# A change to a kernel

A Trainium2 kernel in raw Bass. Each change is traced through the code before it is run; then its result is given, and at the end why.

## The inputs

The reference program's inputs, by name, type and shape:

~~~text
x: float32 [3125, 256]
src: int32 [100000]
dst: int32 [100000]
edge_weight: float32 [100000]
L0_gnn_W: float32 [2, 256, 256]
L0_gnn_attn_l: float32 [2, 256]
L0_gnn_attn_r: float32 [2, 256]
L0_gnn_bias: float32 [2, 256]
L0_ffn_Wg: float32 [256, 8]
L0_ffn_bg: float32 [8]
L0_ffn_W1: float32 [8, 256, 512]
L0_ffn_b1: float32 [8, 512]
L0_ffn_W2: float32 [8, 512, 256]
L0_ffn_b2: float32 [8, 256]
L1_ffn_W_gat: float32 [256, 16]
L1_ffn_att_src: float32 [4, 4]
L1_ffn_att_dst: float32 [4, 4]
L1_ffn_b_gat: float32 [16]
L1_ffn_ln_gamma: float32 [16]
L1_ffn_ln_beta: float32 [16]
L1_ffn_W1: float32 [4, 256, 512]
L1_ffn_b1: float32 [4, 512]
L1_ffn_W2: float32 [4, 512, 256]
L1_ffn_b2: float32 [4, 256]
L1_ffn_edge_index: int32 [2, 65536]
L2_gnn_W_nb: float32 [256, 256]
L2_gnn_b_nb: float32 [256]
L2_gnn_W_self: float32 [256, 256]
L2_gnn_b_self: float32 [256]
L2_ffn_router_w1: float32 [256, 128]
L2_ffn_router_b1: float32 [128]
L2_ffn_router_w2: float32 [128, 6]
L2_ffn_router_b2: float32 [6]
L2_ffn_expert_w1: float32 [6, 256, 256]
L2_ffn_expert_b1: float32 [6, 256]
L2_ffn_expert_w2: float32 [6, 256, 256]
L2_ffn_expert_b2: float32 [6, 256]
L2_ffn_expert_w3: float32 [6, 256, 256]
L2_ffn_expert_b3: float32 [6, 256]
L3_gnn_W: float32 [256, 8, 32]
L3_gnn_att_src: float32 [8, 32]
L3_gnn_att_dst: float32 [8, 32]
L3_gnn_bias: float32 [256]
L3_ffn_router_w: float32 [8, 256]
L3_ffn_w1: float32 [8, 256, 256]
L3_ffn_b1: float32 [8, 256]
L3_ffn_w2: float32 [8, 256, 256]
L3_ffn_b2: float32 [8, 256]
~~~

## The kernel

This version passes the check below. Parts that the changes do not touch are left out, as marked.

~~~python
from contextlib import ExitStack, contextmanager
import concourse.bass as bass
from concourse import mybir
ALU = mybir.AluOpType
ACT = mybir.ActivationFunctionType
F32 = mybir.dt.float32
I32 = mybir.dt.int32
BF16 = mybir.dt.bfloat16
U32 = mybir.dt.uint32
AX = mybir.AxisListType.X
P = 128
D = 256
KT = D // P
LN_EPS = 1e-5
SLOPE = 0.2
U = 5
# ... lines 17 to 21 left out
HALO = 64
# ... lines 23 to 37 left out
    def sb(self, name, shape, dt=F32):
        return self.stack.enter_context(self.nc.sbuf_tensor(f"{self.name}_{name}", shape, dt))
    def sem(self, name):
        s = self.nc.alloc_semaphore(f"{self.name}_{name}")
        self.sems.append(s)
        return s
# ... lines 44 to 54 left out
        sb = lambda n, shape: stack.enter_context(nc.sbuf_tensor(f"{name}_{n}", shape, F32))
# ... lines 56 to 68 left out
        self.eng, self.sem, self.n = eng, sem, 0
# ... lines 70 to 73 left out
    def add(self, ins):
        self.n += 1
        ins.then_inc(self.sem, 1)
    def join(self):
        self.eng.wait_ge(self.sem, self.n)
# ... lines 79 to 81 left out
def when(eng, c, sem, value):
    eng.wait_ge(sem, value)
    eng.sem_inc(c.passed, 1)
# ... lines 85 to 102 left out
        self.keys = nc.dram_tensor(f"{tag}_keys", (1, P * c.NT), F32, kind="Internal").ap()
        self.ranked = nc.dram_tensor(f"{tag}_ranked", (P * c.NT, 4), I32, kind="Internal").ap()
    def allot(self, st, NT):
        sb = lambda n, shape, dt=F32: st.sb(f"{self.tag}_{n}", shape, dt)
        sem = lambda n: st.sem(f"{self.tag}_{n}")
# ... lines 108 to 111 left out
        self.info, self.mine = sb("info", [P, NT, 4], I32), sb("mine", [P, NT, 4], I32)
# ... lines 113 to 120 left out
        self.at, self.at_i = sb("at", [P, NT]), sb("at_i", [P, NT], I32)
# ... lines 122 to 131 left out
        self.asked, self.filled, self.emptied = (sem(n) for n in ("asked", "filled", "emptied"))
# ... lines 133 to 135 left out
def build_graphs(nc, c, m, g, weight, weights_main, wide_row, setting, x):
    NT = c.NT
    HALF = 7
    FLIP = (2, 7)
    F, FG = m.F, g.F
# ... lines 141 to 143 left out
    first, second = (nc.dram_tensor(f"main_{n}", (P * F + HALO, 2), I32, kind="Internal").ap() for n in ("first", "second"))
    ranks = nc.dram_tensor("gate_ranks", (P * NT, 1), I32, kind="Internal").ap()
    with stage(nc, "graphs") as st:
        sb, sem = st.sb, st.sem
# ... lines 148 to 162 left out
        ordered, apart, descents = (sb(n, [P, 1]) for n in ("ordered", "apart", "descents"))
# ... lines 164 to 191 left out
        ps = c.psum
# ... lines 193 to 765 left out
def prepare(nc, c, name, src, weights, width, norm=True, bias=None, attend=None, transposed=False,
            hidden=None, rows=None, own=None, xn_rows=False, scores=None, neighbours=None, keep_xt=False, add=False, ready=None, lead=False, place=None, kept_rows=None, keep_xn=False, row_bias=None, rectify=False, plus=None, xn_to=None, ahead=None, extremes=None):
    NB = c.NT // U
    H = attend[0] if attend else 0
# ... lines 770 to 776 left out
    with stage(nc, name) as st:
        sb, sem = st.sb, st.sem
# ... lines 779 to 781 left out
        xt = sb("xt", [P, 2, U, D]) if not keep_xt else None
        out_rows = sb("rows", [P, c.NT, row_width]) if rows is not None and kept_rows is None else None
# ... lines 784 to 794 left out
        chain_sem, loaded, weighed, flipped_w = (sem(n) for n in ("chain", "loaded", "weighed", "flipped_w"))
        varied, rooted, normed, flipped, turned = (sem(n) for n in ("varied", "rooted", "normed", "flipped", "turned"))
        multiplied, taken, evacuated = (sem(n) for n in ("multiplied", "taken", "evacuated"))
        stored, spread, hidden_in, hidden_out = (sem(n) for n in ("stored", "spread", "hidden_in", "hidden_out"))
        warmed, warm = sb("warmed", [P, 1]), sem("warm")
        ps = c.psum
# ... lines 801 to 1044 left out
def count_neighbours(nc, c, name, table, base_row, counts):
    PAIRS, HI, SUBS = (c.NT + 1) // 2, c.NT, 8
# ... lines 1047 to 1053 left out
    with stage(nc, name) as st:
        sb, sem = st.sb, st.sem
# ... lines 1056 to 1063 left out
        base_f, size = sb("base_f", [1, c.NT + 1]), sb("size", [1, 2 * (PAIRS + 1)])
# ... lines 1065 to 1067 left out
        chain_sem, sized, spread, known = (sem(n) for n in ("chain", "sized", "spread", "known"))
        idx_in, taken, listed, flipped, copied = (sem(n) for n in ("idx_in", "taken", "listed", "flipped", "copied"))
        marked, used, emptied = ([sem(f"{n}_{a}") for a in "ab"] for n in ("marked", "used", "emptied"))
# ... lines 1071 to 1073 left out
        ps = c.psum
# ... lines 1075 to 1095 left out
        with nc.Block() as block:
# ... lines 1097 to 1138 left out
            def _(act):
                def copy(q):
                    when(act, c, flipped, q + 1)
                    act.activation(turned[:, bass.ds((q % 2) * (2 * P), 2 * P)], ps[:, 4, 0:2 * P], ACT.Copy).then_inc(copied, 1)
                def evict(i, s):
# ... lines 1144 to 1146 left out
                    act.activation(out, ps[:, 2 * a:2 * a + 2, 0:J * HI].rearrange("p t (d h) -> p t h d", h=HI), ACT.Copy).then_inc(emptied[a], 1)
# ... lines 1148 to 1158 left out
                with act.Fori(0, trips_n) as e:
                    when(act, c, flipped_x, e + 1)
                    act.activation(turned[:, 0:2 * P], ps[:, 4, 0:2 * P], ACT.Copy).then_inc(copied_x, 1)
            @block.tensor
            def _(pe):
# ... lines 1164 to 1166 left out
                pe.matmul(ps[:, 6, 0:(PAIRS + 1) * 3], c.ones[0:1, :], wide[:, :, :].rearrange("o i k -> o (i k)"), start=True, stop=True).then_inc(spread, 1)
# ... lines 1168 to 1193 left out
                for a in range(2):
                    pe.wait_ge(emptied[a], PAIRS * HALF + 1)
# ... lines 1196 to 1203 left out
            def _(dve):
                ch = Chain(dve, chain_sem)
                for a in range(2):
                    dve.sem_inc(emptied[a], 1)
# ... lines 1208 to 1220 left out
                dve.wait_ge(spread, 1)
# ... lines 1222 to 1275 left out
                with dve.Fori(0, trips_n) as e:
# ... lines 1277 to 1298 left out
                        ch.restart()
                    dve.sem_inc(added_x, 1)
# ... lines 1301 to 1307 stand in the diff
    NG = (c.NT + G - 1) // G
    LAST, COLS = c.NT - (NG - 1) * G, NG * G
# ... lines 1310 to 1312 left out
    assert HI == Q * QH and COLS == c.NT + 1
    with stage(nc, name) as st:
        sb, sem = st.sb, st.sem
# ... lines 1316 to 1322 stand in the diff
        upper, lower, top = (sb(n, [P, 1]) for n in ("upper", "lower", "top"))
        er, z, m, self_w, self_low = (sb(n, [P, COLS]) for n in ("er", "z", "m", "self_w", "self_low"))
        factors = sb("factors", [P, 6, COLS])
        den, ref = sb("den", [P, COLS]), sb("ref", [P, COLS])
        has, now, rden = (sb(n, [P, G]) for n in ("has", "now", "rden"))
        fade, mix = sb("fade", [P, 2, G]), sb("mix", [P, 2, G])
        warmed, warm = sb("warmed", [P, 1]), sem("warm")
# ... lines 1330 to 1338 stand in the diff
        own = own_rows[:, :].rearrange("p (t w) -> p t w", w=RW)
        half = lambda n: bass.ds(n % 2, 1)
        chunk = lambda q: w[:, q * QH:(q + 1) * QH, :].rearrange("p h d -> p (h d)")
# ... lines 1342 to 1349 stand in the diff
        def bands_of(eng):
            eng.wait_ge(known, 1)
            return eng.value_load(bands_i[0:1, 0:1], min_val=1, max_val=1 << 16)
        with nc.Block() as block:
            @block.sync
            def _(sp):
# ... lines 1356 to 1359 left out
                sp.dma_start(all_rows[:, 0:whole, :], rows[0:whole * P, :].rearrange("(t p) w -> p t w", p=P)).then_inc(loaded, 16)
                sp.dma_start(all_rows[0:c.N - whole * P, whole, :], rows[whole * P:c.N, :]).then_inc(loaded, 16)
                for q in range(Q):
                    sp.sem_inc(counts_in[q], 16)
                bands = bands_of(sp)
                with sp.Fori(0, bands) as b:
                    with sp.Fori(0, NG) as g:
                        for q in range(Q):
                            when(sp, c, weighed, (b * NG + g) * Q + (q + 1))
                            when(sp, c, counts_in[q], (b * NG + g) * 16 + 16)
                            sp.dma_start(held_of(b * NG + g, q),
                                         counts[bass.ds(g * P, P), q * (QH * W):(q + 1) * (QH * W)]).then_inc(counts_in[q], 16)
            @block.gpsimd
# ... lines 1373 to 1409 stand in the diff
                    act.activation(fade[:, :, :], fade[:, :, :], ACT.Exp).then_inc(scaled, 1)
                def older(b, g, size):
                    when(act, c, factored, b * NG + g + 1)
                    for k in range(size):
# ... lines 1414 to 1429 stand in the diff
                    for k in range(2):
                        when(act, c, apart, b * 2 + k + 1)
                        part = factors[:, 2:6, :] if k == 0 else factors[:, 0:2, :]
# ... lines 1433 to 1440 stand in the diff
                        group(b, g)
                    group(b, NG - 1, last=True)
                    fades(b, NG - 1)
                    older(b, NG - 1, LAST)
# ... lines 1445 to 1462 stand in the diff
                        when(pe, c, finished, n + 1)
                    when(pe, c, weighed, n * Q + (q + 1) + 2 * Q)
# ... lines 1465 to 1490 stand in the diff
                    group(b, NG - 1, last=True)
            @block.vector
            def _(dve):
                ch = Chain(dve, chain_sem)
                dve.memset(warmed[:, :], 0.0).then_inc(warm, 1)
                ch.add(dve.memset(all_rows[:, whole, :], 0.0))
                ch(dve.memset(all_el[:, whole:whole + 1], 0.0))
                dve.sem_inc(cleared, 1)
                dve.sem_inc(weighed, 2 * Q)
                dve.sem_inc(joined, 2)
# ... lines 1501 to 1529 left out
                if clear:
                    dve.wait_ge(emptied, 1)
                bands = dve.value_load(bands_i[0:1, 0:1], min_val=1, max_val=1 << 16)
                def within(flags, distance):
                    ch(dve.tensor_scalar(flags, distance, upper[:, :], None, ALU.is_le))
                    ch.add(dve.scalar_tensor_tensor(flags, distance, lower[:, :], flags, ALU.is_gt, ALU.mult))
                def arguments(b):
# ... lines 1537 to 1539 left out
                    ch.add(dve.tensor_scalar(factors[:, B, :], z[:, :], KEPT, 0.0, ALU.mult, ALU.min))
                    ch.add(dve.tensor_scalar(factors[:, DD, :], z[:, :], -KEPT, 0.0, ALU.mult, ALU.min))
                    ch(dve.tensor_scalar(factors[:, SA, :], own_far[:, :], upper[:, :], 0.0, ALU.subtract, ALU.min))
                    ch(dve.tensor_scalar(factors[:, SC, :], factors[:, SA, :], SLOPE, None, ALU.mult))
                    dve.sem_inc(apart, 1)
                    within(own_inside[:, :], own_far[:, :])
                    when(dve, c, raised, b * 2 + 1)
                    ch.add(dve.tensor_tensor(self_w[:, :], factors[:, SA, :], factors[:, B, :], ALU.mult))
# ... lines 1548 to 1554 stand in the diff
                    ch(dve.tensor_scalar(factors[:, C, :], factors[:, A, :], SLOPE, None, ALU.mult))
                    dve.sem_inc(apart, 1)
                    within(inside[:, :], far[:, :])
                    when(dve, c, raised, b * 2 + 2)
# ... lines 1559 to 1565 stand in the diff
                        dve.tensor_tensor(chunk(q), chunk(q), low_of(n * Q + q), ALU.max).then_inc(joined, 1)
                        return
# ... lines 1568 to 1574 stand in the diff
                    when(dve, c, joined, n * Q + (q + 3))
                    when(dve, c, counts_in[q], n * 16 + 32)
                    dve.tensor_tensor(chunk(q), chunk(q), held_of(n, q), ALU.mult).then_inc(weighed, 1)
                def compare(b, g, size):
# ... lines 1579 to 1586 stand in the diff
                    ch(dve.tensor_tensor(fade[:, 1, 0:size], m[:, mine], now_, ALU.subtract))
                    ch.add(dve.tensor_scalar(fade[:, :, :], fade[:, :, :], 0.0, None, ALU.min))
                    ch(dve.tensor_copy(ref[:, mine], now_))
                    dve.sem_inc(lowered, 1)
                def factor(b, g, size):
                    n = b * NG + g
# ... lines 1593 to 1625 stand in the diff
                    weigh(b, g, 4)
                with dve.Fori(0, bands) as b:
                    ch.restart()
                    arguments(b)
                    group(b, 0, first=True)
# ... lines 1631 to 1634 left out
                    compare(b, NG - 1, LAST)
                    factor(b, NG - 1, LAST)
                    blend(b, NG - 1, LAST)
# ... lines 1638 to 1641 left out
def attend_features(nc, c, name, counts, base_row, rows, own, neighbours, ends, out):
    HI, G, Q = c.NT, 2, 5
    QH, W = HI // Q, G * P
    NG = (c.NT + G - 1) // G
# ... lines 1646 to 1648 left out
    state = nc.dram_tensor(f"{name}_state", (NG * G * P, ST), F32, kind="Internal").ap()
    with stage(nc, name) as st:
        sb, sem = st.sb, st.sem
# ... lines 1652 to 1657 left out
        diag = dist[:, 0:1, :].rearrange("p o (k n) -> p (o k) n", n=P)
# ... lines 1659 to 1661 left out
        levels, level, turnover, cut = (sb(n, [P, k]) for n, k in (("levels", 1), ("level", 1), ("turnover", 1), ("cut", 2)))
        seen, mine = sb("seen", [P, 2, G, ST]), sb("mine", [P, 2, G, D])
        top, scale, whole_sum, has = sb("top", [P, G, D]), sb("scale", [P, G, D]), sb("sums", [P, G, 2 * D]), sb("has", [P, G, D])
# ... lines 1665 to 1669 left out
        ended, flipped, gapped, gap_flipped, squared, spread = (sem(n) for n in ("ended", "flipped", "gapped", "gap_flipped", "squared", "spread"))
        deep, deepened = sem("deep"), sem("deepened")
        apart, raised, ready, multiplied = (sem(n) for n in ("apart", "raised", "ready", "multiplied"))
        leading, high_part, rest, mid_part, cast, chosen = (sem(n) for n in ("leading", "high_part", "rest", "mid_part", "cast", "chosen"))
        seen_in, lowered, scaled, finished, stored = (sem(n) for n in ("seen_in", "lowered", "scaled", "finished", "stored"))
        ps = c.psum
        def bands_of(eng):
            eng.wait_ge(known, 1)
            return eng.value_load(bands_i[0:1, 0:1], min_val=1, max_val=1 << 16)
# ... lines 1679 to 1685 left out
        with nc.Block() as block:
            @block.sync
            def _(sp):
                def rows_back(q):
                    last = min((q + 1) * QH, whole)
                    for k, target in enumerate((score_rows, feature_rows)):
                        sp.dma_start(target[:, q * QH:last, :],
                                     rows[q * QH * P:last * P, k * D:(k + 1) * D].rearrange("(t p) w -> p t w", p=P)).then_inc(rows_in[q], 16)
# ... lines 1694 to 1701 left out
                bands = bands_of(sp)
                with sp.Fori(0, bands) as b:
                    def loads(b, g, n):
                        for q in range(Q):
                            n = (b * NG + g) * Q + q
                            when(sp, c, cast, n + 1)
                            sp.dma_start(stage_of(n), counts[bass.ds(g * P, P), q * (QH * W):(q + 1) * (QH * W)]).then_inc(counts_in[q], 16)
# ... lines 1709 to 1715 left out
            def _(pool):
                pool.wait_ge(begun, 16)
                pool.sem_inc(finished, 2)
                bands = bands_of(pool)
# ... lines 1720 to 1731 left out
            def _(act):
# ... lines 1733 to 1735 left out
                bands = bands_of(act)
                with act.Fori(0, bands) as b:
                    def parts(q):
                        span = slice(q * QH, (q + 1) * QH)
                        when(act, c, leading, b * Q + (q + 1))
                        act.activation(table[:, 0, span, :], whole_rows[:, :, :], ACT.Copy).then_inc(high_part, 1)
                        when(act, c, rest, b * Q + (q + 1))
                        act.activation(table[:, 1, span, :], whole_rows[:, :, :], ACT.Copy).then_inc(mid_part, 1)
                        if q + 1 < Q:
                            when(act, c, apart, b * Q + (q + 2))
                            act.activation(dist[:, :, :], dist[:, :, :], ACT.Exp).then_inc(raised, 1)
                    def counted(g, q):
                        n = (b * NG + g) * Q + q
                        when(act, c, counts_in[q], (b * NG + g) * 16 + 16)
                        act.activation(stage_of(n), stage_of(n), ACT.Relu, scale=-1.0, bias=cut[:, 0:1]).then_inc(chosen, 1)
                        when(act, c, multiplied, n + 1)
                        when(act, c, chosen, n + 1)
                        act.activation(count[:, q * QH:(q + 1) * QH, :].rearrange("p h d -> p (h d)"), stage_of(n), ACT.Relu,
                                       scale=-1.0, bias=cut[:, 1:2]).then_inc(cast, 1)
                    when(act, c, apart, b * Q + 1)
                    act.activation(dist[:, :, :], dist[:, :, :], ACT.Exp).then_inc(raised, 1)
# ... lines 1757 to 1759 left out
                    def group(b, g, n):
# ... lines 1761 to 1765 left out
                        act.activation(scale[:, 0:n, :], scale[:, 0:n, :], ACT.Exp).then_inc(scaled, 1)
# ... lines 1767 to 1776 left out
            def _(pe):
                pe.sem_inc(multiplied, Q)
                pe.wait_ge(deep, 1)
                pe.matmul(ps[:, 7, 0:1], c.ones[0:1, :], deepest[:, 1:2], start=True, stop=True).then_inc(deepened, 1)
# ... lines 1781 to 1786 left out
                pe.transpose(ps[0:1, 5, 0:P], gap[:, 0:1], c.ident[:, :]).then_inc(gap_flipped, 1)
                pe.wait_ge(squared, 1)
                pe.matmul(ps[:, 6, 0:D], c.ones[:, :], diag[:, :, :].rearrange("p k n -> p (k n)"), start=True, stop=True).then_inc(spread, 1)
                bands = bands_of(pe)
                with pe.Fori(0, bands) as b:
                    def products(b, g, n):
                        for q in range(Q):
# ... lines 1794 to 1804 left out
                            ins.then_inc(multiplied, 1)
                    groups(pe, b, products)
            @block.vector
            def _(dve):
# ... lines 1809 to 1849 left out
                dve.wait_ge(spread, 1)
# ... lines 1851 to 1857 left out
                bands = dve.value_load(bands_i[0:1, 0:1], min_val=1, max_val=1 << 16)
                over = lambda tile, n: tile.unsqueeze(1).broadcast_to([P, n, D])
                with dve.Fori(0, bands) as b:
                    ch.restart()
                    def differences(q):
                        mine = score_rows[:, q * QH:(q + 1) * QH, :]
# ... lines 1864 to 1938 left out
def attend_heads_beside_experts(nc, c, name, table, base_row, rows, H, bias, tiny, router, w_in, b_in, w_out, b_out, out):
    DH = D // H
    VW = H * (DH + 1)
    RW = D + H
    E, HT = w_in.shape[0], w_in.shape[2] // P
    G = 4
    SIZES = (1,) + (G,) * ((c.NT - 1) // G)
# ... lines 1946 to 1948 left out
    with stage(nc, name) as st:
        sb, sem = st.sb, st.sem
# ... lines 1951 to 1962 left out
        xt = sb("xt", [P, G, KT, P])
# ... lines 1964 to 1974 left out
        ps = c.psum
# ... lines 1976 to 1978 left out
        def tiles(eng, tile, step):
# ... lines 1980 to 1993 left out
            last = len(SIZES) - 1
# ... lines 1995 to 2002 left out
        with nc.Block() as block:
# ... lines 2004 to 2150 left out
            def _(dve):
# ... lines 2152 to 2161 left out
                spread = lambda ap, n: ap.unsqueeze(2).broadcast_to([P, H, n])
# ... lines 2163 to 2292 left out
def attend_beside_experts(nc, c, name, table, base_row, step_rows, rows, own_rows, bias, tiny, place, agg, ahead, y):
    H, DH = 4, 4
    VW = H * DH
    RW = VW + 2 * H
    E, HT = ahead.E, ahead.HT
    C = U
# ... lines 2299 to 2304 left out
    by_gate = nc.dram_tensor(f"{name}_by_gate", (c.NT * P, VW), F32, kind="Internal").ap()
    with stage(nc, name) as st:
        sb, sem = st.sb, st.sem
# ... lines 2308 to 2327 left out
        shifted, weighed, closed, kept, placed = (sem(n) for n in ("shifted", "weighed", "closed", "kept", "placed"))
        product, hidden, used, emptied, y_out = (sem(n) for n in ("product", "hidden", "used", "emptied", "y_out"))
        ps = c.psum
        xt = c.xt[:, :].rearrange("p (t k n) -> p t k n", k=KT, n=P)
# ... lines 2332 to 2566 left out
def combine(nc, c, name, y, E):
    C = U
# ... lines 2569 to 2571 left out
        sb, sem = st.sb, st.sem
# ... lines 2573 to 2605 left out
class WeightRows:
    def __init__(self, st, c, setting, t, room=ENTRY):
        sb = st.sb
# ... lines 2609 to 2612 left out
        self.at, self.at_i = sb("set_at", [P, 1]), sb("set_at_i", [P, 1], I32)
# ... lines 2614 to 2617 left out
        self.last = setting.entries.shape[0] - 1
# ... lines 2619 to 2629 left out
    def clear(self, dve, ch):
        c, t, at, at_i = self.c, self.t, self.at, self.at_i
# ... lines 2632 to 2688 left out
def gate(nc, c, name, E, mode, agg=None, gamma=None, beta=None):
    NT = c.NT
    with stage(nc, name) as st:
        sb, sem = st.sb, st.sem
# ... lines 2693 to 2695 left out
        if agg is not None:
            W = 16
# ... lines 2698 to 2703 left out
        with nc.Block() as block:
# ... lines 2705 to 2710 left out
            def _(dve):
                ch = Chain(dve, chain_sem)
                if agg is not None:
                    a3 = agg[:, :].rearrange("p (t w) -> p t w", w=16)
                    sp16 = lambda ap: ap.unsqueeze(2).broadcast_to([P, NT, 16])
                    across = lambda ap: ap.unsqueeze(1).broadcast_to([P, NT, 16])
# ... lines 2717 to 2787 left out
def route_experts(nc, c, name, E, two_softmax, func, layers, routed, done, setting=None):
    inner, (w_last, b_last) = layers[:-1], layers[-1]
    C = 2
    W = C * P
    NT, NL = c.NT, len(inner)
# ... lines 2793 to 2797 left out
    Q, PART, HI = 2 * NT, 10, C * (most + 1)
# ... lines 2799 to 2801 left out
    with stage(nc, name) as st:
        sb, sem = st.sb, st.sem
# ... lines 2804 to 2813 left out
        xin, xt, y = sb("xin", [P, C, D]), sb("xt", [P, KT, W]), sb("y", [P, C, D])
# ... lines 2815 to 2817 left out
        to, none, later = (sb(n, [P, HI]) for n in ("to", "none", "later"))
# ... lines 2819 to 2824 left out
        marked, scaled, joined, pointed, finished = (sem(n) for n in ("marked", "scaled", "joined", "pointed", "finished"))
# ... lines 2826 to 2832 left out
        ps = c.psum
# ... lines 2834 to 2848 left out
        with nc.Block() as block:
# ... lines 2850 to 2969 left out
            def _(dve):
# ... lines 2971 to 3029 left out
                for k in range(PARTS):
                    mine = slice(k * PART, (k + 1) * PART)
                    if k >= 2:
                        dve.wait_ge(joined, k - 1)
# ... lines 3034 to 3041 left out
                dve.wait_ge(joined, PARTS)
# ... lines 3043 to 3095 left out
                for t in range(NT if two_softmax else 0):
# ... lines 3097 to 3099 left out
                    for weight, rows in ((w1, c.xt), (w2, got)):
                        mine = rows[:, t * D:(t + 1) * D]
                        ch(dve.scalar_tensor_tensor(target, mine, weight[:, t:t + 1], target, ALU.mult, ALU.add))
                ch.join()
def gnn_transformer_kernel(nc, a, out):
    c = Core()
    c.N = a["x"].shape[0]
    c.NT = -(-c.N // P)
    NT = c.NT
    rows_of = lambda w: nc.dram_tensor(f"rows_{w}_{nc.next_id()}", (c.N, w), F32, kind="Internal").ap()
    own_of = lambda w: nc.dram_tensor(f"own_{w}_{nc.next_id()}", (NT * P, w), F32, kind="Internal").ap()
# ... lines 3111 to 3114 left out
    with ExitStack() as ctx:
        def sb(name, shape, dt=F32):
            return ctx.enter_context(nc.sbuf_tensor(name, shape, dt))
        c.x = sb("x", [P, NT * D])
        c.xt = sb("xt", [P, NT * D])
# ... lines 3120 to 3123 left out
        c.ident, c.before, c.ones = sb("ident", [P, P]), sb("before", [P, P]), sb("ones", [P, P])
# ... lines 3125 to 3127 left out
        c.psum = ctx.enter_context(nc.psum_tensor("ps", [P, 8, 512], F32))
# ... lines 3129 to 3133 left out
        c.first = sb("first", [P, 2, 2])
        wide_row = sb("wide_row", [1, 1], I32)
        table_main = nc.dram_tensor("table_main", (blocks_of(E_main, in_main) * P * in_main[0], 1), I32, kind="Internal").ap()
        counts = nc.dram_tensor("counts", (-(-NT // 2) * P, NT * 2 * P), F32, kind="Internal").ap()
# ... lines 3138 to 3143 left out
        entries_of = lambda name, F: nc.dram_tensor(name, (P * F // SLOTS, ENTRY), I32, kind="Internal").ap()
        entries_main, weights_main, entries_gate = (entries_of(*v) for v in (("entries_main", F_main), ("weights_main", F_main), ("entries_gate", F_gate)))
        with stage(nc, "begin") as st:
            counted, filled = (st.sem(n) for n in ("counted", "filled"))
            ids_i = st.sb("ids_i", [P, NT], I32)
            with nc.Block() as block:
# ... lines 3150 to 3156 left out
                def _(pool):
                    pool.iota(iota_i[:, :], pattern=[[1, D]], base=0, channel_multiplier=0).then_inc(counted, 1)
                    pool.iota(ids_i[:, :], pattern=[[P, NT]], base=0, channel_multiplier=1).then_inc(counted, 1)
                    pool.memset(c.ident[:, :], 0.0).then_inc(filled, 1)
                    pool.memset(c.before[:, :], 1.0).then_inc(filled, 1)
                    pool.wait_ge(filled, 2)
                    pool.affine_select(out=c.ident[:, :], in_=c.ident[:, :], compare_op=ALU.not_equal, fill=1.0,
                                       base=0, pattern=[[-1, P]], channel_multiplier=1)
                    pool.affine_select(out=c.before[:, :], in_=c.before[:, :], compare_op=ALU.is_gt, fill=0.0,
                                       base=0, pattern=[[1, P]], channel_multiplier=-1)
        setting.entries, setting.weights = entries_main, weights_main
        gate_src, gate_dst = a["L1_ffn_edge_index"][0, :], a["L1_ffn_edge_index"][1, :]
        main_graph = Graph(nc, c, "main", a["dst"], a["src"], E_main, F_main, 14, NT, table_main, base_main, entries_main, in_main)
        gate_graph = Graph(nc, c, "gate", gate_dst, gate_src, E_gate, F_gate, 16, 2 * NT, table_gate, base_gate, entries_gate, in_gate, steps_gate)
# ... lines 3171 to 3183 stand in the diff
        y = nc.dram_tensor("l1_y", (4, NT * P, D), F32, kind="Internal").ap()
        rows, own = rows_of(16 + 8), own_of(16 + 8)
        flat = lambda v: v.rearrange("h d -> (h d)")
# ... lines 3187 to 3195 left out
        rows, own = rows_of(2 * D), own_of(2 * D)
        with nc.sbuf_tensor("l2_ends", [P, 2, D], F32) as ends:
            prepare(nc, c, "l2p", c.x, (a["L2_gnn_W_self"], a["L2_gnn_W_nb"]), 2 * D, transposed=True,
                    bias=[(0, a["L2_gnn_b_self"]), (D, a["L2_gnn_b_nb"])], rows=rows, own=own, xn_rows=True, neighbours=c.xt, extremes=ends)
# ... lines 3200 to 3205 left out
        rows = rows_of(D + 8)
# ... lines 3207 to 3226 left out
~~~

## The check

Each version is built for the chip and then run in the instruction-level simulator with its race detector on. The run must end, and the outputs must be finite and agree with the reference within bounds. A version can fail by a data race, a semaphore race, a deadlock, NaN or inf, wrong values, a read of memory that it has not written, or a refusal by the build. The simulator fills memory that was never written with NaN and refuses most reads of bytes that still belong to an earlier tile.

## Change 1, to the kernel above

~~~diff
--- before.py
+++ after.py
@@ -1301,7 +1301,7 @@
                     when(dve, c, settled, e + 2)
                     ch(dve.tensor_copy(where_i[:, :], where[:, :]))
                     dve.sem_inc(told, 1)
-def attend_dense(nc, c, name, counts, rows, own_rows, out, clear):
+def attend_dense(nc, c, name, counts, rows, own_rows, out, clear, per_tile):
     RW = D + 2
     HI, G, Q = c.NT, 2, 5
     QH, W = HI // Q, G * P
@@ -1316,7 +1316,10 @@
         all_rows, all_el = sb("all_rows", [P, HI, RW]), sb("all_el", [P, HI])
         held = sb("held", [P, 2, HI, W])
         w, low = sb("w", [P, HI, W]), sb("low", [P, 2, QH * W])
-        diag, self_d = sb("diag", [P, 2 * G, P]), sb("self_d", [P, G, P])
+        diag = sb("diag", [P, 2 * G, P])
+        tall, across = sb("tall", [2 * COLS, P]), sb("across", [P, 2, 2, W])
+        rows_turned, rows_out, rows_kept, across_in = (sem(n) for n in ("rows_turned", "rows_out", "rows_kept", "across_in"))
+        own_mix, all_den = sb("own_mix", [P, G]), sb("all_den", [P, G])
         far, own_far, inside, own_inside, under = (sb(n, [P, COLS]) for n in ("far", "own_far", "inside", "own_inside", "under"))
         ends, ends_t, ends_d, spans = sb("ends", [P, 2]), sb("ends_t", [2, 1]), sb("ends_d", [2, 2]), sb("spans", [P, 3])
         gap, bands_i = sb("gap", [1, 1]), sb("bands_i", [1, 1], I32)
@@ -1330,9 +1333,9 @@
         chain_sem, cleared, loaded, known = (sem(n) for n in ("chain", "cleared", "loaded", "known"))
         counts_in = [sem(f"counts_in_{q}") for q in range(Q)]
         ended, ended_t, ended_d, el_in = sem("ended"), sem("ended_t"), sem("ended_d"), sem("el_in")
-        apart, raised, selfed, cut, emptied = (sem(n) for n in ("apart", "raised", "selfed", "cut", "emptied"))
-        diagonal, spread, selves, lifted, joined = (sem(n) for n in ("diagonal", "spread", "selves", "lifted", "joined"))
-        weighed, multiplied, summed = (sem(n) for n in ("weighed", "multiplied", "summed"))
+        apart, raised, cut, emptied = (sem(n) for n in ("apart", "raised", "cut", "emptied"))
+        diagonal, spread, lifted, joined = (sem(n) for n in ("diagonal", "spread", "lifted", "joined"))
+        weighed, multiplied = (sem(n) for n in ("weighed", "multiplied"))
         lowered, scaled, factored, faded, finished = (sem(n) for n in ("lowered", "scaled", "factored", "faded", "finished"))
         ps = c.psum
         A, C, B, DD, SA, SC = range(6)
@@ -1342,8 +1345,9 @@
         low_of = lambda n: low[:, half(n), :].rearrange("p o n -> p (o n)")
         low_at = lambda n, h: low[:, half(n), h * W:(h + 1) * W].rearrange("p o n -> p (o n)")
         held_of = lambda n, q: held[:, half(n), q * QH:(q + 1) * QH, :].rearrange("p o h d -> p (o h d)")
-        spread_of = lambda n, a, b: ps[:, bass.ds(4 + n % 2, 1), a:b].rearrange("p o n -> p (o n)")
-        spread_too = lambda n: ps[:, bass.ds(6 + n % 2, 1), 0:W].rearrange("p o n -> p (o n)")
+        spread_now, spread_too = ps[:, 4, :], ps[:, 6, 0:W]
+        spread_of = lambda n, which, first: (spread_now[:, which * W:(which + 1) * W] if first else
+                                             across[:, bass.ds(n % 2, 1), which, :].rearrange("p o n -> p (o n)"))
         sums_of = lambda n, k, size: ps[:, bass.ds((n % 2) * G + k, 1), 0:size].rearrange("p o n -> p (o n)")
         dens_of = lambda n, size: ps[:, bass.ds((n % 2) * G, size), D:D + 1].rearrange("p k n -> p (k n)")
         out_of = lambda g, k: out[:, bass.ds((g * G + k) * D, D)]
@@ -1373,37 +1377,46 @@
             def _(pool):
                 if clear:
                     pool.memset(out[:, :], 0.0).then_inc(emptied, 1)
+                bands = bands_of(pool)
+                with pool.Fori(0, bands) as b:
+                    when(pool, c, rows_kept, b * 16 + 16)
+                    with pool.Fori(1, NG) as g:
+                        n = b * NG + g
+                        when(pool, c, weighed, n * Q + Q)
+                        pool.dma_start(across[:, bass.ds(n % 2, 1), :, :].rearrange("p o k w -> p (o k) w"),
+                                       bass.AP(per_tile.tensor, g * W, [[0, P], [COLS * P, 2], [1, W]])).then_inc(across_in, 16)
             @block.scalar
             def _(act):
                 act.wait_ge(warm, 1)
                 act.activation(warmed[:, :], warmed[:, :], ACT.Exp)
                 bands = bands_of(act)
-                def diagonals(b, g):
+                def diagonals(b):
+                    for k in range(G):
+                        act.activation(diag[:, k, :], c.ident[:, :], ACT.Copy, scale=factors[:, B, k:k + 1])
+                    for k in range(G):
+                        ins = act.activation(diag[:, G + k, :], c.ident[:, :], ACT.Copy, scale=factors[:, DD, k:k + 1])
+                    ins.then_inc(diagonal, 1)
+                def keep_rows(b):
+                    when(act, c, rows_turned, b + 1)
+                    when(act, c, rows_kept, b * 16)
+                    act.activation(tall[:, :], ps[0:2 * COLS, 5, 0:P], ACT.Copy).then_inc(rows_out, 1)
+                    when(act, c, rows_out, b + 1)
+                    act.dma_start(per_tile.rearrange("(r p) -> r p", p=P), tall[:, :]).then_inc(rows_kept, 16)
+                def lift(b, g, q, first):
                     n = b * NG + g
-                    when(act, c, spread, n + 1)
-                    for k in range(G):
-                        act.activation(diag[:, k, :], c.ident[:, :], ACT.Copy, scale=factors[:, B, bass.ds(g * G + k, 1)])
-                    for k in range(G):
-                        ins = act.activation(diag[:, G + k, :], c.ident[:, :], ACT.Copy, scale=factors[:, DD, bass.ds(g * G + k, 1)])
-                    ins.then_inc(diagonal, 1)
-                def own_diagonals(b, g, size):
-                    when(act, c, summed, b * NG + g + 1)
-                    for k in range(size):
-                        ins = act.activation(self_d[:, k, :], c.ident[:, :], ACT.Copy, scale=self_w[:, bass.ds(g * G + k, 1)])
-                    ins.then_inc(selves, 1)
-                def lift(b, g, q):
-                    n = b * NG + g
-                    if q == 0:
-                        when(act, c, spread, n + 2)
+                    if q == 0 and first:
+                        when(act, c, spread, b + 1)
+                    if q == 0 and not first:
+                        when(act, c, across_in, (b * (NG - 1) + g) * 16)
                     when(act, c, joined, n * Q + (q + 1))
                     for h in range(QH):
                         at = q * QH + h
-                        ins = act.activation(low_at(n * Q + q, h), spread_of(n, W, 2 * W), ACT.Copy, scale=factors[:, C, at:at + 1])
+                        ins = act.activation(low_at(n * Q + q, h), spread_of(n, 1, first), ACT.Copy, scale=factors[:, C, at:at + 1])
                     if q not in BY_VECTOR:
                         when(act, c, multiplied, n * Q + (q + 1))
                         for h in range(QH):
                             at = q * QH + h
-                            ins = act.activation(w[:, at, :], spread_of(n, 0, W), ACT.Copy, scale=factors[:, A, at:at + 1])
+                            ins = act.activation(w[:, at, :], spread_of(n, 0, first), ACT.Copy, scale=factors[:, A, at:at + 1])
                     ins.then_inc(lifted, 1)
                 def fades(b, g):
                     when(act, c, lowered, b * NG + g + 1)
@@ -1414,16 +1427,13 @@
                         ins = act.activation(out_of(g, k), out_of(g, k), ACT.Copy, scale=mix[:, 0, k:k + 1])
                     ins.then_inc(faded, 1)
                 def group(b, g, first=False, last=False):
-                    lift(b, g, 0)
-                    lift(b, g, 1)
-                    lift(b, g, 2)
-                    if not last:
-                        diagonals(b, g + 1)
-                    lift(b, g, 3)
+                    lift(b, g, 0, first)
+                    lift(b, g, 1, first)
+                    lift(b, g, 2, first)
+                    lift(b, g, 3, first)
                     if not first:
                         fades(b, g - 1)
-                    lift(b, g, 4)
-                    own_diagonals(b, g, LAST if last else G)
+                    lift(b, g, 4, first)
                     if not first:
                         older(b, g - 1, G)
                 with act.Fori(0, bands) as b:
@@ -1433,8 +1443,8 @@
                         act.activation(part, part, ACT.Exp).then_inc(raised, 1)
                         if k == 0:
                             when(act, c, raised, b * 2 + 1)
-                            diagonals(b, 0)
-                    when(act, c, selfed, b + 1)
+                            diagonals(b)
+                            keep_rows(b)
                     when(act, c, cut, b + 1)
                     group(b, 0, first=True)
                     with act.Fori(1, NG - 1) as g:
@@ -1445,18 +1455,17 @@
             @block.tensor
             def _(pe):
                 pe.sem_inc(multiplied, Q)
-                pe.sem_inc(spread, 1)
-                pe.sem_inc(summed, 1)
                 pe.wait_ge(ended, 1)
                 pe.transpose(ps[0:2, 7, 0:P], ends[:, :], c.ident[:, :]).then_inc(ended_t, 1)
                 pe.wait_ge(ended_d, 1)
                 pe.matmul(ps[:, 7, P:P + 2], c.ones[0:2, :], ends_d[:, :], start=True, stop=True).then_inc(ended_t, 1)
                 bands = bands_of(pe)
-                def spreads(b, g):
-                    n = b * NG + g
-                    when(pe, c, diagonal, n + 1)
-                    pe.matmul(spread_of(n, 0, 2 * W), c.ones[:, :], diag[:, :, :].rearrange("p k n -> p (k n)"), start=True, stop=True)
-                    pe.matmul(spread_too(n), c.ones[:, :], diag[:, 0:G, :].rearrange("p k n -> p (k n)"), start=True, stop=True).then_inc(spread, 1)
+                def spreads(b):
+                    when(pe, c, raised, b * 2 + 1)
+                    pe.transpose(ps[0:2 * COLS, 5, 0:P], factors[:, B:DD + 1, :].rearrange("p k t -> p (k t)"), c.ident[:, :]).then_inc(rows_turned, 1)
+                    when(pe, c, diagonal, b + 1)
+                    pe.matmul(spread_now, c.ones[:, :], diag[:, :, :].rearrange("p k n -> p (k n)"), start=True, stop=True)
+                    pe.matmul(spread_too, c.ones[:, :], diag[:, 0:G, :].rearrange("p k n -> p (k n)"), start=True, stop=True).then_inc(spread, 1)
                 def products(b, g, q, size):
                     n = b * NG + g
                     if q == 0:
@@ -1465,26 +1474,17 @@
                     for k in range(size):
                         for h in range(QH):
                             at = q * QH + h
-                            ins = pe.matmul(sums_of(n, k, D + 1), w[:, at, k * P:(k + 1) * P], all_rows[:, at, 1:RW], start=(at == 0), stop=False)
+                            ins = pe.matmul(sums_of(n, k, D + 1), w[:, at, k * P:(k + 1) * P], all_rows[:, at, 1:RW], start=(at == 0), stop=(at == HI - 1))
                     ins.then_inc(multiplied, 1)
-                def own_products(b, g, size):
-                    n = b * NG + g
-                    when(pe, c, selves, n + 1)
-                    for k in range(size):
-                        ins = pe.matmul(sums_of(n, k, D + 1), self_d[:, k, :], own_rows[:, bass.ds((g * G + k) * RW + 1, D + 1)], start=False, stop=True)
-                    ins.then_inc(summed, 1)
                 def group(b, g, last=False):
                     size = LAST if last else G
                     products(b, g, 0, size)
                     products(b, g, 1, size)
-                    if not last:
-                        spreads(b, g + 1)
                     products(b, g, 2, size)
                     products(b, g, 3, size)
                     products(b, g, 4, size)
-                    own_products(b, g, size)
                 with pe.Fori(0, bands) as b:
-                    spreads(b, 0)
+                    spreads(b)
                     pe.wait_ge(loaded, 32)
                     with pe.Fori(0, NG - 1) as g:
                         group(b, g)
@@ -1548,7 +1548,6 @@
                     ch(dve.tensor_tensor(self_low[:, :], factors[:, SC, :], factors[:, DD, :], ALU.mult))
                     ch(dve.tensor_tensor(self_w[:, :], self_w[:, :], self_low[:, :], ALU.max))
                     ch(dve.tensor_tensor(self_w[:, :], self_w[:, :], own_inside[:, :], ALU.mult))
-                    dve.sem_inc(selfed, 1)
                     dve.wait_ge(el_in, 32)
                     ch(dve.tensor_scalar(far[:, 0:HI], all_el[:, :], spans[:, 0:1], None, ALU.subtract))
                     ch(dve.tensor_scalar(factors[:, A, :], far[:, :], upper[:, :], 0.0, ALU.subtract, ALU.min))
@@ -1559,7 +1558,7 @@
                     ch.join()
                     ch(dve.tensor_tensor(factors[:, A:C + 1, :], factors[:, A:C + 1, :], inside[:, :].unsqueeze(1).broadcast_to([P, 2, COLS]), ALU.mult))
                     dve.sem_inc(cut, 1)
-                def join(b, g, q):
+                def join(b, g, q, first):
                     n = b * NG + g
                     when(dve, c, lifted, n * Q + (q + 1))
                     if q not in BY_VECTOR:
@@ -1568,7 +1567,7 @@
                     when(dve, c, multiplied, n * Q + (q + 1))
                     for h in range(QH):
                         at = q * QH + h
-                        ins = dve.scalar_tensor_tensor(w[:, at, :], spread_too(n), factors[:, A, at:at + 1], low_at(n * Q + q, h), ALU.mult, ALU.max)
+                        ins = dve.scalar_tensor_tensor(w[:, at, :], spread_too if first else spread_of(n, 0, False), factors[:, A, at:at + 1], low_at(n * Q + q, h), ALU.mult, ALU.max)
                     ins.then_inc(joined, 1)
                 def weigh(b, g, q):
                     n = b * NG + g
@@ -1579,8 +1578,9 @@
                     n = b * NG + g
                     mine = bass.ds(g * G, size)
                     has_, now_ = has[:, 0:size], now[:, 0:size]
-                    when(dve, c, summed, n + 2)
-                    ch(dve.tensor_scalar(has_, dens_of(n, size), 0.0, 0.5, ALU.is_gt, ALU.subtract))
+                    when(dve, c, multiplied, n * Q + 2 * Q)
+                    ch(dve.tensor_tensor(all_den[:, 0:size], dens_of(n, size), self_w[:, mine], ALU.add))
+                    ch(dve.tensor_scalar(has_, all_den[:, 0:size], 0.0, 0.5, ALU.is_gt, ALU.subtract))
                     ch(dve.scalar_tensor_tensor(now_, has_, -2.0 * START, m[:, mine], ALU.mult, ALU.min))
                     ch(dve.tensor_tensor(now_, now_, ref[:, mine], ALU.max))
                     ch.add(dve.tensor_tensor(fade[:, 0, 0:size], ref[:, mine], now_, ALU.subtract))
@@ -1593,33 +1593,38 @@
                     mine = bass.ds(g * G, size)
                     when(dve, c, scaled, n + 1)
                     ch.add(dve.tensor_tensor(mix[:, 0, 0:size], den[:, mine], fade[:, 0, 0:size], ALU.mult))
-                    ch(dve.tensor_tensor(mix[:, 1, 0:size], dens_of(n, size), fade[:, 1, 0:size], ALU.mult))
+                    ch(dve.tensor_tensor(mix[:, 1, 0:size], all_den[:, 0:size], fade[:, 1, 0:size], ALU.mult))
                     ch(dve.tensor_tensor(den[:, mine], mix[:, 0, 0:size], mix[:, 1, 0:size], ALU.add))
                     ch(dve.tensor_scalar(rden[:, 0:size], den[:, mine], 1e-37, None, ALU.max))
                     ch(dve.reciprocal(rden[:, 0:size], rden[:, 0:size]))
                     ch.add(dve.tensor_tensor(mix[:, 0, 0:size], mix[:, 0, 0:size], rden[:, 0:size], ALU.mult))
                     ch(dve.tensor_tensor(mix[:, 1, 0:size], fade[:, 1, 0:size], rden[:, 0:size], ALU.mult))
                     dve.sem_inc(factored, 1)
+                    ch.add(dve.tensor_tensor(own_mix[:, 0:size], self_w[:, mine], mix[:, 1, 0:size], ALU.mult))
                 def blend(b, g, size):
                     when(dve, c, faded, b * NG + g + 1)
                     for k in range(size):
                         ch.add(dve.scalar_tensor_tensor(out_of(g, k), sums_of(b * NG + g, k, D), mix[:, 1, k:k + 1], out_of(g, k), ALU.mult, ALU.add))
                     ch.join()
+                    for k in range(size):
+                        mine = own_rows[:, bass.ds((g * G + k) * RW + 1, D)]
+                        ch.add(dve.scalar_tensor_tensor(out_of(g, k), mine, own_mix[:, k:k + 1], out_of(g, k), ALU.mult, ALU.add))
+                    ch.join()
                     dve.sem_inc(finished, 1)
                 def group(b, g, first=False):
                     ch.restart()
-                    join(b, g, 0)
-                    join(b, g, 1)
+                    join(b, g, 0, first)
+                    join(b, g, 1, first)
                     weigh(b, g, 0)
-                    join(b, g, 2)
+                    join(b, g, 2, first)
                     weigh(b, g, 1)
                     if not first:
                         compare(b, g - 1, G)
-                    join(b, g, 3)
+                    join(b, g, 3, first)
                     weigh(b, g, 2)
                     if not first:
                         factor(b, g - 1, G)
-                    join(b, g, 4)
+                    join(b, g, 4, first)
                     weigh(b, g, 3)
                     if not first:
                         blend(b, g - 1, G)
@@ -3171,13 +3176,14 @@
         build_graphs(nc, c, main_graph, gate_graph, a["edge_weight"].bitcast(I32), weights_main, wide_row, setting, a["x"])
         by_block = lambda w: w.rearrange("(k p) n -> p k n", p=P)
         count_neighbours(nc, c, "count", table_main, base_main, counts)
+        per_tile = nc.dram_tensor("l0_per_tile", (2 * (NT + 1) * P,), F32, kind="Internal").ap()
         for l in range(2):
             rows = rows_of(D + 2)
             with nc.sbuf_tensor(f"own_rows_{l}", [P, NT * (D + 2)], F32) as own_rows:
                 prepare(nc, c, f"l0p{l}", c.xt if l else c.x, by_block(a["L0_gnn_W"][l]), D, norm=(l == 0), rectify=(l == 1),
                         attend=(1, a["L0_gnn_attn_l"][l], a["L0_gnn_attn_r"][l]), rows=rows, lead=True, kept_rows=own_rows,
                         row_bias=a["L0_gnn_bias"][l])
-                attend_dense(nc, c, f"l0a{l}", counts, rows, own_rows, c.xt, l == 0)
+                attend_dense(nc, c, f"l0a{l}", counts, rows, own_rows, c.xt, l == 0, per_tile)
         prepare(nc, c, "l0f", c.x, by_block(a["L0_ffn_Wg"]), 8, plus=c.xt, bias=[(0, a["L0_ffn_bg"])], scores=c.lg, keep_xn=True, xn_to=routed)
         route_experts(nc, c, "l0e", 8, False, ACT.Gelu, [(a["L0_ffn_W1"], a["L0_ffn_b1"]), (a["L0_ffn_W2"], a["L0_ffn_b2"])], routed, done,
                       setting=setting)
~~~

### Trace

1. Hunks in order.
   - `attend_dense` gains `per_tile`.
   - Buffers: `self_d` goes; `tall [2*COLS,P]`, `across [P,2,2,W]`, `own_mix` and `all_den` come, with semaphores `rows_turned`, `rows_out`, `rows_kept`, `across_in`.
   - Semaphores `selfed`, `selves`, `summed` go.
   - `spread_of` reads bank 4 for the first group and `across[n % 2]` afterwards; `spread_too` is fixed at bank 6.
   - Pool: a loop of DMAs from `per_tile` into `across`.
   - ACT: `diagonals` once a band, `keep_rows`, `lift(..., first)`.
   - PE: a transpose into bank 5, `spreads` once a band, no own products, `stop=(at == HI - 1)`.
   - DVE: `join` with `first`, `all_den`, `own_mix`, a second loop in `blend`.
   - Caller: `per_tile` in DRAM, `2*(NT+1)*P` elements.

2. Shapes. `HI == Q * QH and COLS == c.NT + 1` makes NT an odd multiple of 5; take NT=25: COLS=26, NG=13, G=2, W=256, LAST=1. `tall` is [52,128]. The transpose input `factors[:, B:DD + 1, :]` is rows 2 and 3, contiguous, [128,52], and its output is `ps[0:52, 5, 0:128]`, 512 bytes in one bank. Legal.

3. `per_tile` addressing. Row r of `tall` is B tile r for r<26 and DD tile r-26 after that. The Pool AP starts at `g * W` = 2g*128, so tiles 2g and 2g+1, and steps `COLS * P` from B to DD. For g=12 the last element is 3328+12*256+255 = 6655, and the size is 6656. In bounds. The destination `[P,2,256]` matches `[[0,P],[.,2],[1,W]]`. A repeated source is allowed by the Trainium skill's DMA rules.

4. Who writes `tall` and `per_tile` before they are read? ACT waits `rows_turned` b+1, copies into `tall`, waits `rows_out` b+1, then starts the DMA. Pool waits `rows_kept` at b*16+16. Every row of `per_tile` is written. Overwriting `tall` in band b waits `rows_kept` b*16, the full count of the earlier stores. Closed.

5. Can band b overwrite `per_tile` while Pool DMAs of band b-1 still read it? ACT's final lift of band b-1 waits `(b-1)*12+12` times 16, the full total of all loads issued by then. Only the full total is met when all have landed. Closed.

6. PSUM banks. Sums use 0 to 3, `spread_now` 4, the transpose 5, `spread_too` 6. ACT reads bank 5 while PE may write bank 4: different banks. Band b+1 rewrites 4 and 6 after `diagonal` b+2, which ACT raises after `apart` from DVE's next `arguments`, so after DVE's reads of bank 6. Bank 5's earlier read precedes `raised` on ACT's strict FIFO. Closed.

7. Removed waits. `spread` now starts at 0 and rises once a band; ACT waits b+1. `compare` waits `multiplied` at n*Q+2*Q: the initial Q plus Q*(n+1) gives exactly that. Printed waits on `summed`, `selves` and `selfed` are gone together with their increments. PE still waits `finished` before it reuses a sums pair.

8. Deadlock? PE's transpose needs `raised` 2b+1, which ACT raised before `keep_rows`; ACT then waits on a transpose that nothing else holds. Pool at g=1, b=0 needs `weighed` 10, and DVE's `dve.sem_inc(weighed, 2 * Q)` gives 10. At g=2 it needs 15, group 0's five chunks, which use bank 4 and not `across`. No cycle.

9. Overwriting `across`. The load for n waits `weighed` n*Q+Q. Less the initial 2Q, that is (n-1)*Q chunks, groups 0 to n-2. Slot n%2 was last read by n-2 or an earlier group, by lifts on ACT and joins on DVE, both before its weighing. For b=1, g=1, n=14: slot 0, last user n=12, the final group of band 0. The slot is free when the load starts. Closed.

10. Can the count on `across_in` be met by another load? ACT in group g waits `(b * (NG - 1) + g) * 16`: 16 for g=1, 32 for g=2. Pool issues load 1 at `weighed` 10 and load 2 at `weighed` 15. Between them Pool has only `when(pool, c, weighed, n * Q + Q)`; nothing waits on `across_in`.
   - `weighed` 15 follows from group 0 alone. Group 0 takes its spreads from banks 4 and 6, and DVE issues `weigh(b, g, 4)` of group 0 before its join of group 1. So load 2 may start without ACT having passed its wait for 16.
   - In a middle trip, load 6 waits for groups 0 to 4; load 5 is first needed by group 5. Again both may be in flight.
   - Each load raises the one semaphore by 16 in engine steps. The Trainium skill's DMA page warns that two DMAs in flight on one semaphore can pass a wait before the earlier has landed, and advises one semaphore per slot in flight. The same queue does not order completion, by that page.
   - Thus 16 can be made up of 15 steps of load 1 and one of load 2.

11. Comparison with the load beside it. SP's two-slot `held` has the matching `weighed` wait and also `when(sp, c, counts_in[q], (b * NG + g) * 16 + 16)`, so each load starts only after its predecessor on that semaphore has landed. The Pool loop has no such line. The `known` and `rows_kept` waits of Pool do not separate trips within a band. The suspicion of step 10 stands.

12. DVE additions. `all_den` takes one PSUM operand and `self_w` from SBUF, which is legal. `all_den` is written in `compare` and read in `factor` of the same group. `own_mix` is added to the chain after `mix[:, 1]` and is read in `blend` only after the first `ch.join()`. The second loop writes `out_of` after that join and is joined before `finished`. The bodies of `Chain.__call__` and `restart` are left out. Numerically self_w*own*mix replaces the former PE sum, and the denominator gains the same `self_w`.

13. Space. Per partition `self_d` gives back 1024 bytes; `tall` 512, `across` 4096 and 16 more are added, net about 3.6 KB. The core buffers are partly left out, so the total cannot be formed.

14. Weighing. Values, shapes, banks and liveness close. The one open place is `across_in`: successive Pool loads share it with no order between the second's increments and ACT's wait for the first. Bytes may usually land in time, but the wait can be met by different increments, which the race detector should report. The first failure expected is a semaphore race; the read of `across` before its data lands is its consequence.

Verdict before the run: it fails with a semaphore race (chance of passing: 10 in 100).

### Result

The version failed with a semaphore race.

~~~text
SemaphoreRace: Pool (I-5693) increments semaphore 104:l0a0_across_in from 16 to 32 and is not ordered after Activation (I-5993)'s wait for it >= 16, which can be met by Pool (I-5693) (incremented it to 16) and also by this update: on hardware the wait may pass after either.
~~~

## Trying a fix

Step 10 found this: `l0a0_across_in` is its shared semaphore, Pool's I-5693 the load that raises 16 to 32, Activation's I-5993 the wait for 16 in `lift`. Each Pool load must start only after the preceding load's full count, across bands too.

~~~diff
--- before.py
+++ after.py
@@ -1384,4 +1384,5 @@
                         n = b * NG + g
                         when(pool, c, weighed, n * Q + Q)
+                        when(pool, c, across_in, (b * (NG - 1) + (g - 1)) * 16)
                         pool.dma_start(across[:, bass.ds(n % 2, 1), :, :].rearrange("p o k w -> p (o k) w"),
                                        bass.AP(per_tile.tensor, g * W, [[0, P], [COLS * P, 2], [1, W]])).then_inc(across_in, 16)
~~~

Before load g of band b, exactly `b * (NG - 1) + (g - 1)` loads were issued, so the wait is for their full total and the first one is for 0. Every later increment then follows the increments that ACT's wait counts. The wait needs only loads already started, so it adds no cycle, and no buffer grows. The remaining risk is a second fault that the race hid, such as a space or value fault resting on lines left out. Chance of passing: 85 in 100.

The patched version passed the check.

The run confirms that step 10's fault was the only one the check met: with each Pool load held until the previous one has fully landed, the build and the simulator pass; the patched version was not run on a chip. The patch cures the fault. It gives up having two loads into `across` in flight at once, and keeps both slots and the path through `per_tile`.

## Why change 1 failed

The deciding rule is in the Trainium skill's DMA page: two DMAs in flight on one semaphore can pass a wait before the earlier has landed. By that page a chip is exposed too: ACT can read `across` stale. Not run on a chip. Before the change no DMA fed these reads: PE wrote each group's spreads to PSUM and raised `spread` by 1, after `diagonals` on ACT had released that group.

The trace in hindsight. The forecast was right, and by the real cause. Steps 10 and 11 decided it and hold: the first on the two loads in flight, the second on the contrast with SP, which waits `counts_in[q]` before each reload. Step 12 noted that the bodies of `Chain.__call__` and `restart` are left out, and step 13 that the space total cannot be formed. The patched version adds only the one wait and passes the check, so the check raises nothing on the addressing, banks, values and space that steps 2 to 9, 12 and 13 examined.

To carry over. When a DMA in a loop is double-buffered but keeps one semaphore, check that each new issue waits for the previous load's full count, as SP does with `counts_in[q]`, or on something that follows the consumer's wait for that count; a wait that only shows the slot to be free does not order the counts.
